# Start-up order, transpose PSUM double-buffering, step ordering and split final tile in a fused layer norm, window attention and ternary projection kernel

A Trainium2 kernel in raw Bass for eight cores, reviewed for correctness before it was run.

## The reference

~~~python
import numpy as np
import jax
import jax.numpy as jnp
def _softmax(x, axis=-1):
    return jax.nn.softmax(x, axis=axis)
def _gelu(x):
    return jax.nn.gelu(x, approximate=True)
def _silu(x):
    return jax.nn.silu(x)
def _sigmoid(x):
    return jax.nn.sigmoid(x)
def _layernorm(x, axis=-1, eps=1e-5):
    m = jnp.mean(x, axis=axis, keepdims=True)
    v = jnp.var(x, axis=axis, keepdims=True)
    return (x - m) / jnp.sqrt(v + eps)
def _scatter_add(tgt, idx, src, axis=0):
    return tgt.at[idx].add(src)
def _segment_sum(src, seg, n):
    return jax.ops.segment_sum(src, seg, n)
kernel_name = 'mk_prb_d1_jaxref_1024_a4d800'
def setup_inputs(seed: int = 0):
    np.random.seed(seed)
    _w = jnp.asarray
    def _L0_attn_setup():
        import jax, jax.numpy as jnp
        import numpy as np
        B, S, H = (2, 8192, 1024)
        NUM_HEADS = 16
        HEAD_DIM = H // NUM_HEADS
        KERNEL = 7
        DILATION = 1
        SCALE = 1.0 / np.sqrt(HEAD_DIM)
        key = jax.random.key(seed)
        ks = jax.random.split(key, 9)
        init = 0.02
        return {'hidden_states': jax.random.normal(ks[0], (B, S, H), dtype=jnp.float32), 'w_q': jax.random.normal(ks[1], (H, H), dtype=jnp.float32) * init, 'b_q': jnp.zeros((H,), dtype=jnp.float32), 'w_k': jax.random.normal(ks[2], (H, H), dtype=jnp.float32) * init, 'b_k': jnp.zeros((H,), dtype=jnp.float32), 'w_v': jax.random.normal(ks[3], (H, H), dtype=jnp.float32) * init, 'b_v': jnp.zeros((H,), dtype=jnp.float32), 'w_o': jax.random.normal(ks[4], (H, H), dtype=jnp.float32) * init, 'b_o': jnp.zeros((H,), dtype=jnp.float32)}
    _L0_attn_in = _L0_attn_setup()
    def _L0_ffn_setup():
        import jax, jax.numpy as jnp
        import numpy as np
        EPS = 1e-05
        @jax.custom_vjp
        def ste_quantize(w):
            scale = jnp.maximum(jnp.mean(jnp.abs(w)), EPS)
            return jnp.clip(jnp.round(w / scale), -1.0, 1.0)
        def _ste_fwd(w):
            return (ste_quantize(w), None)
        def _ste_bwd(_, g):
            return (g,)
        ste_quantize.defvjp(_ste_fwd, _ste_bwd)
        key = jax.random.key(seed)
        k1, k2 = jax.random.split(key)
        x = jax.random.normal(k1, (8, 8192, 1024), dtype=jnp.float32)
        weight = jax.random.normal(k2, (1024, 1024), dtype=jnp.float32) * 0.02
        return {'x': x, 'weight': weight}
    _L0_ffn_in = _L0_ffn_setup()
    _d = {
        "L0_attn_hidden_states": _L0_attn_in["hidden_states"],
        "L0_attn_w_q": _L0_attn_in["w_q"],
        "L0_attn_b_q": _L0_attn_in["b_q"],
        "L0_attn_w_k": _L0_attn_in["w_k"],
        "L0_attn_b_k": _L0_attn_in["b_k"],
        "L0_attn_w_v": _L0_attn_in["w_v"],
        "L0_attn_b_v": _L0_attn_in["b_v"],
        "L0_attn_w_o": _L0_attn_in["w_o"],
        "L0_attn_b_o": _L0_attn_in["b_o"],
        "L0_ffn_weight": _L0_ffn_in["weight"],
    }
    _x0 = _d["L0_attn_hidden_states"]
    _d["L0_attn_hidden_states"] = jax.random.normal(jax.random.fold_in(jax.random.key(seed), 1), (2, 16384, 1024), dtype=_x0.dtype)
    del _x0
    return _d
def reference(L0_attn_hidden_states, L0_attn_w_q, L0_attn_b_q, L0_attn_w_k, L0_attn_b_k, L0_attn_w_v, L0_attn_b_v, L0_attn_w_o, L0_attn_b_o, L0_ffn_weight):
    def _L0_attn_ref(hidden_states, w_q, b_q, w_k, b_k, w_v, b_v, w_o, b_o):
        import jax, jax.numpy as jnp
        import numpy as np
        B, S, H = (2, 8192, 1024)
        NUM_HEADS = 16
        HEAD_DIM = H // NUM_HEADS
        KERNEL = 7
        DILATION = 1
        SCALE = 1.0 / np.sqrt(HEAD_DIM)
        b, s, h = hidden_states.shape
        q = hidden_states @ w_q + b_q
        k = hidden_states @ w_k + b_k
        v = hidden_states @ w_v + b_v
        q = q.reshape(b, s, NUM_HEADS, HEAD_DIM).transpose(0, 2, 1, 3)
        k = k.reshape(b, s, NUM_HEADS, HEAD_DIM).transpose(0, 2, 1, 3)
        v = v.reshape(b, s, NUM_HEADS, HEAD_DIM).transpose(0, 2, 1, 3)
        offsets = (jnp.arange(KERNEL) - KERNEL // 2) * DILATION
        idx = jnp.arange(s)[:, None] + offsets[None, :]
        valid = (idx >= 0) & (idx < s)
        idx_c = jnp.clip(idx, 0, s - 1)
        k_win = k[:, :, idx_c, :]
        v_win = v[:, :, idx_c, :]
        scores = jnp.einsum('bhsd,bhskd->bhsk', q, k_win) * SCALE
        scores = jnp.where(valid[None, None], scores, -jnp.inf)
        attn = jax.nn.softmax(scores, axis=-1)
        out = jnp.einsum('bhsk,bhskd->bhsd', attn, v_win)
        out = out.transpose(0, 2, 1, 3).reshape(b, s, h)
        return out @ w_o + b_o
    def _L0_ffn_ref(x, weight):
        import jax, jax.numpy as jnp
        import numpy as np
        EPS = 1e-05
        @jax.custom_vjp
        def ste_quantize(w):
            scale = jnp.maximum(jnp.mean(jnp.abs(w)), EPS)
            return jnp.clip(jnp.round(w / scale), -1.0, 1.0)
        def _ste_fwd(w):
            return (ste_quantize(w), None)
        def _ste_bwd(_, g):
            return (g,)
        ste_quantize.defvjp(_ste_fwd, _ste_bwd)
        w_ternary = ste_quantize(weight)
        scale = jnp.maximum(jnp.mean(jnp.abs(weight)), EPS)
        return jnp.einsum('bsi,oi->bso', x, w_ternary * scale)
    x = L0_attn_hidden_states
    xn = _layernorm(x, axis=-1)
    x = x + _L0_attn_ref(xn, L0_attn_w_q, L0_attn_b_q, L0_attn_w_k, L0_attn_b_k, L0_attn_w_v, L0_attn_b_v, L0_attn_w_o, L0_attn_b_o) + _L0_ffn_ref(xn, L0_ffn_weight)
    return x
~~~

## The kernel before

This version passed the check below.

~~~python
import contextlib
import ml_dtypes
import numpy as np
import concourse.bass as bass
import concourse.mybir as mybir
from concourse.bass_utils import run_bass_kernel_spmd
F32 = mybir.dt.float32
BF16 = mybir.dt.bfloat16
AF = mybir.ActivationFunctionType
ALU = mybir.AluOpType
AX = mybir.AxisListType
H = 1024
NH = 16
NC = 8
OWN = 4096
TQ = 122
KW = 128
NW = 34
BW = 4
NB = (NW + BW - 1) // BW
BQ = BW * TQ
BK = BQ + KW - TQ
NL = 33
NO = OWN // KW
RT = 5
RC = RT * KW
AR = 2 * KW
ROWS = NL * KW
NEG = -1.0e30
def nwin(b):
    return min(BW, NW - BW * b)
def own_rows(i):
    return min(TQ, OWN - TQ * i)
def first_tile(b):
    return BQ * b // KW
def last_tile(b):
    return (TQ * (BW * b + nwin(b)) + KW - TQ - 1) // KW
def out_block(t):
    return min(b for b in range(NB) if first_tile(b) <= t and t + 1 <= last_tile(b))
def out_step(t):
    return (KW * t + KW - 1) // TQ
class Queues:
    def __init__(self):
        self.items = {e: [] for e in ("sync", "gpsimd", "tensor", "vector", "scalar")}
        self.count = {}
        self.point = {}
        self.seen = {e: {} for e in self.items}
    def do(self, eng, f, key=None):
        sem = None
        if key is not None:
            sem = eng
            self.count[sem] = self.count.get(sem, 0) + 1
            self.point[key] = (sem, self.count[sem])
        self.items[eng].append((f, sem, 1))
    def dma(self, eng, slot, f, key):
        self.count[slot] = self.count.get(slot, 0) + 16
        self.point[key] = (slot, self.count[slot])
        self.items[eng].append((f, slot, 16))
    def need(self, eng, *keys):
        for key in keys:
            sem, value = self.point[key]
            if self.seen[eng].get(sem, 0) < value:
                self.seen[eng][sem] = value
                self.items[eng].append((None, sem, value))
def build_program():
    nc = bass.Bass("TRN2", target_bir_lowering=False)
    x_h = nc.dram_tensor("x", [ROWS, H], F32, kind="ExternalInput").ap()
    w_h = {n: nc.dram_tensor(n, [H, H], F32, kind="ExternalInput").ap()
           for n in ("wq", "wk", "wv", "wo", "wft")}
    bias_h = nc.dram_tensor("bias", [128, 24], F32, kind="ExternalInput").ap()
    bo_h = nc.dram_tensor("bo", [128, H], F32, kind="ExternalInput").ap()
    id_h = nc.dram_tensor("idm", [128, 128], BF16, kind="ExternalInput").ap()
    mk_h = nc.dram_tensor("mk", [128, 3 * KW], F32, kind="ExternalInput").ap()
    out_h = nc.dram_tensor("out", [OWN, H], F32, kind="ExternalOutput").ap()
    q = Queues()
    NX, NR, NP = 3, 4, 3
    tile_of = {out_step(t): t for t in range(NO)}
    slots = (["cm", "cb", "ci", "bo"] + [f"{n}{k}" for n in ("wq", "wk", "wv", "wo") for k in range(2)] + [f"x{k}" for k in range(5)] + [f"r{k}" for k in range(NR)]
             + [f"o{k}" for k in range(NR)] + [f"t{k}{j}" for k in range(3) for j in range(RT)] + [f"te{k}" for k in range(2)]
             + [f"f{k}" for k in range(8)])
    with contextlib.ExitStack() as st:
        def sb(name, cols, dt):
            return st.enter_context(nc.sbuf_tensor(name, [128, cols], dt))
        def ps(name, cols=1024, dt=F32):
            return st.enter_context(nc.psum_tensor(name, [128, cols], dt))
        w_b = {n: sb(n + "_b", 8 * H, BF16) for n in ("wq", "wk", "wv", "wo", "wft")}
        xnt = [sb(f"xnt{k}", 8 * RC, BF16) for k in range(3)]
        qt = [sb(f"qt{k}", 8 * BQ + 8, BF16) for k in range(2)]
        kt = [sb(f"kt{k}", 8 * BK, BF16) for k in range(2)]
        v_sb = [sb(f"v{k}", H, BF16) for k in range(2)]
        x_sb = [sb(f"x{k}", H, F32) for k in range(NX)]
        xn = [sb(f"xn{k}", H, BF16) for k in range(2)]
        sm = [sb(f"sm{k}", 8 * KW, F32) for k in range(2)]
        en = [sb(f"en{k}", 8 * KW, BF16) for k in range(2)]
        et2 = sb("et", 2 * H, BF16)
        et = [et2[:, H * k:H * k + H] for k in range(2)]
        idm = sb("idm_sb", 128, BF16)
        att = sb("att", 8 * AR, BF16)
        xr = [sb(f"xr{k}", H, F32) for k in range(NR)]
        brow = sb("brow", H, F32)
        mk = sb("mk_sb", 3 * KW, F32)
        bias = sb("bias_sb", 24, F32)
        bq8 = sb("bq8", 8, F32)
        bvb = sb("bvb", 8 * 128, BF16)
        ones = sb("ones", 128, F32)
        cst = sb("cst", 4, F32)
        bst = [sb(f"bst{k}", 12, F32) for k in range(2)]
        mv = [sb(f"mv{k}", 4, F32) for k in range(2)]
        nmx = [sb(f"nmx{k}", 8, F32) for k in range(2)]
        den = [sb(f"den{k}", 8, F32) for k in range(2)]
        rec = [sb(f"rec{k}", 8, F32) for k in range(2)]
        wab = sb("wab", 16, F32)
        p_p, p_s, p_f = ps("p_p", 512 * NP), ps("p_s"), ps("p_f")
        p_a = ps("p_a", 512)
        p_t = p_a[:, :].bitcast(BF16)
        wf32 = ([xr[k][:, :] for k in range(NR)]
                + [xnt[2][:, 2 * H * k:2 * H * k + 2 * H].bitcast(F32) for k in range(2)]
                + [et2[:, :].bitcast(F32), att[:, :].bitcast(F32)])
        sems = {n: st.enter_context(nc.semaphore("s_" + n))
                for n in ["sync", "gpsimd", "tensor", "vector", "scalar"] + slots}
        block = st.enter_context(nc.Block())
        def rows_of(b, c, row, n):
            lo = c * RC + row - KW * first_tile(b)
            return xnt[b % 3][:, lo:lo + n]
        def weight_load(n, half):
            cols = slice(512 * half, 512 * half + 512)
            for k in range(2):
                q.dma("gpsimd", f"{n}{half}", lambda e, k=k: e.dma_start(
                    w_b[n][:, 4 * k * H:(4 * k + 4) * H].rearrange("p (c n) -> p c n", c=4, n=H)[:, :, cols],
                    w_h[n][512 * k:512 * k + 512, cols].rearrange("(c p) n -> p c n", c=4, p=128)),
                    ("w", n, half))
        def constant_load():
            q.dma("sync", "cb", lambda e: e.dma_start(bias[:, :], bias_h[:, :]), "bias")
            q.dma("sync", "cm", lambda e: e.dma_start(mk[:, :], mk_h[:, :]), "mk")
        def consts():
            q.do("vector", lambda e: e.memset(ones[:, :], 1.0))
            q.do("vector", lambda e: e.memset(cst[:, 0:1], 1e-5))
            for k in range(2):
                q.do("vector", lambda e, k=k: e.memset(en[k][:, :], 0.0), "en0")
            for k in range(2):
                q.do("vector", lambda e, k=k: e.memset(qt[k][:, 8 * BQ:8 * BQ + 8], 0.0), "qt0")
            q.do("vector", lambda e: e.memset(cst[:, 1:2], -0.5), "cst")
        def bias_forms():
            q.need("vector", "bias")
            q.do("vector", lambda e: e.tensor_scalar_mul(bq8[:, :], bias[:, 0:8], 0.125), "bq8")
            q.do("vector", lambda e: e.tensor_copy(
                bvb[:, :].rearrange("p (c n) -> p c n", c=8, n=128),
                bias[:, 16:24][:, :, None].broadcast_to([128, 8, 128])), "bvb")
        def x_at(r):
            return {3: sm[0], 4: sm[1]}.get(r, x_sb[r % NX])
        def x_load(r):
            if r >= 5:
                q.need("sync", ("xn", {6: 0, 7: 1}.get(r, r - NX)))
            q.dma("sync", f"x{r % 5}", lambda e: e.dma_start(
                x_at(r)[:, :], x_h[KW * r:KW * r + KW, :]), ("x", r))
        def stats(r):
            xs, bs, m = x_at(r), bst[r % 2], mv[r % 2]
            q.need("vector", ("x", r), "cst")
            for k in range(2):
                q.do("vector", lambda e, k=k: e.bn_stats(
                    bs[:, 6 * k:6 * k + 6], xs[:, 512 * k:512 * k + 512]), ("bst", r, k))
            q.need("vector", ("bst", r, 1))
            if r >= 2:
                q.need("vector", ("xn", r - 2))
            q.do("vector", lambda e: e.bn_aggr(m[:, 0:2], bs[:, 0:12]), ("mv", r))
        def rstd(r):
            m = mv[r % 2]
            q.need("scalar", ("mv", r))
            q.do("scalar", lambda e: e.activation(
                m[:, 2:3], m[:, 1:2], AF.Ln, bias=cst[:, 0:1]), ("ln", r))
            q.need("scalar", ("ln", r))
            q.do("scalar", lambda e: e.activation(
                m[:, 3:4], m[:, 2:3], AF.Exp, scale=cst[:, 1:2]), ("rstd", r))
        def normalise(r):
            xs, m, xo = x_at(r), mv[r % 2], xn[r % 2]
            q.need("vector", ("rstd", r))
            if r >= 2:
                q.need("vector", *xn_read[r - 2])
            q.do("vector", lambda e: e.tensor_scalar(
                xo[:, :], xs[:, :], m[:, 0:1], m[:, 3:4], ALU.subtract, ALU.mult), ("xn", r))
        xn_read = {r: [] for r in range(NL)}
        def region_free(eng, b):
            if b == 2:
                q.need(eng, ("ternk", 4), ("ternk", 5))
            if b >= 3:
                t = max(t for t in range(NO) if out_block(t) == b - 3)
                q.need(eng, ("f", t), ("v", BW * (b - 3) + BW - 1), ("qk", b - 3))
        def region_at(b, r):
            lo = KW * (r - first_tile(b))
            return xnt[b % 3][:, :].rearrange("p (c n) -> p c n", c=8, n=RC)[:, :, lo:lo + KW]
        def xn_by_dma(b, r):
            q.need("sync", ("xn", r))
            region_free("sync", b)
            q.dma("sync", f"t{b % 3}{r - first_tile(b)}", lambda e: e.dma_start_transpose(region_at(b, r), xn[r % 2][:, :]),
                  ("xnt", b, r))
            xn_read[r].append(("xnt", b, r))
        t_last = []
        def xn_by_pe(r, *blocks):
            q.need("tensor", ("xn", r), "idm")
            if t_last:
                q.need("tensor", t_last[-1])
            for c in range(8):
                q.do("tensor", lambda e, c=c: e.transpose(
                    p_t[:, KW * c:KW * c + KW], xn[r % 2][:, 128 * c:128 * c + 128], idm[:, :]),
                    ("txn", r) if c == 7 else None)
            xn_read[r].append(("txn", r))
            for b in blocks:
                q.need("scalar", ("txn", r))
                q.do("scalar", lambda e, b=b: e.copy(
                    region_at(b, r), p_t.rearrange("p (c n) -> p c n", c=8, n=KW)), ("xnt", b, r))
                t_last.append(("xnt", b, r))
        jobs = [0]
        def next_bank():
            n = jobs[0]
            jobs[0] += 1
            if n >= NP:
                q.need("tensor", ("pev", n - NP))
            return n, p_p[:, 512 * (n % NP):512 * (n % NP) + 512]
        def tiles_of(b):
            return range(first_tile(b), last_tile(b) + 1)
        def q_job(b, c):
            n, bank = next_bank()
            m = TQ * nwin(b)
            q.need("tensor", ("w", "wq", c // 4), *[("xnt", b, r) for r in tiles_of(b)])
            for k in range(8):
                q.do("tensor", lambda e, k=k: e.matmul(
                    bank[:, 0:m],
                    w_b["wq"][:, k * H + 128 * c:k * H + 128 * c + 128],
                    rows_of(b, k, BQ * b + 3, m),
                    start=(k == 0), stop=(k == 7)), ("pj", n) if k == 7 else None)
            q.need("scalar", ("pj", n), "bq8")
            if b >= 2:
                q.need("scalar", ("s", BW * (b - 2) + BW - 1, 1))
            q.do("scalar", lambda e: e.activation(
                qt[b % 2][:, c * BQ:c * BQ + m], bank[:, 0:m], AF.Identity,
                bias=bq8[:, c:c + 1], scale=0.125), ("pev", n))
            q.point[("q", b, c)] = q.point[("pev", n)]
        def k_job(b, c, by="vector"):
            n, bank = next_bank()
            m = TQ * nwin(b) + KW - TQ
            q.need("tensor", ("w", "wk", c // 4), *[("xnt", b, r) for r in tiles_of(b)])
            for k in range(8):
                q.do("tensor", lambda e, k=k: e.matmul(
                    bank[:, 0:m],
                    w_b["wk"][:, k * H + 128 * c:k * H + 128 * c + 128],
                    rows_of(b, k, BQ * b, m),
                    start=(k == 0), stop=(k == 7)), ("pj", n) if k == 7 else None)
            q.point[("qk", b)] = q.point[("pj", n)]
            q.need(by, ("pj", n), "bias")
            if b >= 2:
                q.need(by, ("s", BW * (b - 2) + BW - 1, 1))
            to = kt[b % 2][:, c * BK:c * BK + m]
            if by == "vector":
                q.do("vector", lambda e: e.tensor_scalar(
                    to, bank[:, 0:m], bias[:, 8 + c:9 + c], None, ALU.add), ("pev", n))
            else:
                q.do("scalar", lambda e: e.activation(
                    to, bank[:, 0:m], AF.Identity, bias=bias[:, 8 + c:9 + c]), ("pev", n))
            q.point[("k", b, c)] = q.point[("pev", n)]
        v_open = {}
        def v_job(i, jh):
            b, w = divmod(i, BW)
            n, bank = next_bank()
            q.need("tensor", ("w", "wv", jh), *[("xnt", b, r) for r in tiles_of(b)])
            for k in range(8):
                q.do("tensor", lambda e, k=k: e.matmul(
                    bank, rows_of(b, k, TQ * i, KW),
                    w_b["wv"][:, k * H + 512 * jh:k * H + 512 * jh + 512],
                    start=(k == 0), stop=(k == 7)), ("pj", n) if k == 7 else None)
            if jh == 1:
                q.point[("v", i)] = q.point[("pj", n)]
            v_open[(i, jh)] = (n, bank)
        def v_evict(i, jh):
            n, bank = v_open.pop((i, jh))
            q.need("scalar", ("pj", n))
            if i >= 2:
                q.need("scalar", ("av", i - 2, 1))
            q.do("scalar", lambda e: e.copy(v_sb[i % 2][:, 512 * jh:512 * jh + 512], bank), ("pev", n))
            q.point[("vsb", i, jh)] = q.point[("pev", n)]
        def scores(i, hf):
            b, w = divmod(i, BW)
            q.need("tensor", "qt0")
            for c in range(4 * hf, 4 * hf + 4):
                q.need("tensor", ("q", b, min(c + 1, 7)), ("k", b, c))
            if i >= 1 or hf:
                q.need("tensor", ("sadd", i, 0) if hf else ("sadd", i - 1, 1))
            for c in range(4 * hf, 4 * hf + 4):
                for par in range(2):
                    col = 512 * par + KW * (c % 4)
                    rows = slice(64 * par, 64 * par + 64)
                    q.do("tensor", lambda e, c=c, col=col, rows=rows: e.matmul(
                        p_s[:, col:col + KW],
                        qt[b % 2][rows, c * BQ + w * TQ:c * BQ + w * TQ + KW],
                        kt[b % 2][rows, c * BK + w * TQ:c * BK + w * TQ + KW],
                        start=True, stop=True),
                        ("s", i, hf) if (c % 4 == 3 and par == 1) else None)
        def heads(t, n=TQ):
            return t[0:n, :].rearrange("p (h n) -> p h n", h=8, n=KW)
        def mask_max(i, hf):
            mt = 0 if i == 0 else (2 if i == NW - 1 else 1)
            q.need("vector", ("s", i, hf), "mk")
            if i >= 1:
                q.need("vector", ("en", i - 1, hf))
            q.do("vector", lambda e: e.tensor_tensor(
                heads(sm[hf]), heads(p_s),
                mk[0:TQ, KW * mt:KW * mt + KW][:, None, :].broadcast_to([TQ, 8, KW]),
                ALU.add), ("sadd", i, hf))
            q.need("vector", ("sadd", i, hf))
            if i >= 1:
                q.need("vector", ("exp", i - 1, hf))
            q.do("vector", lambda e: e.tensor_reduce(
                nmx[hf][0:TQ, :], heads(sm[hf]), AX.X, ALU.max, negate=True), ("nmx", i, hf))
        def exps(i, hf, of=range(8)):
            q.need("scalar", ("nmx", i, hf))
            if i >= 1:
                q.need("scalar", ("rec", i - 1, hf))
            for h in of:
                q.do("scalar", lambda e, h=h: e.activation(
                    sm[hf][0:TQ, KW * h:KW * h + KW], sm[hf][0:TQ, KW * h:KW * h + KW], AF.Exp,
                    bias=nmx[hf][0:TQ, h:h + 1], accum_out=den[hf][0:TQ, h:h + 1]),
                    ("exp", i, hf) if h == 7 else None)
        def weights(i, hf):
            q.need("vector", ("exp", i, hf))
            q.do("vector", lambda e: e.reciprocal(rec[hf][0:TQ, :], den[hf][0:TQ, :]), ("rec", i, hf))
            q.need("vector", ("rec", i, hf))
            if i >= 1:
                q.need("vector", ("et", i - 1, hf))
            else:
                q.need("vector", "en0")
            q.do("vector", lambda e: e.tensor_tensor(
                heads(en[hf]), heads(sm[hf]),
                rec[hf][0:TQ, :][:, :, None].broadcast_to([TQ, 8, KW]), ALU.mult), ("en", i, hf))
        def e_transpose(i, hf):
            q.need("sync", ("en", i, hf), ("av", i - 1, hf) if i >= 1 else ("ternk", 6))
            q.dma("sync", f"te{hf}", lambda e: e.dma_start_transpose(
                et[hf].rearrange("p (h n) -> p h n", h=8, n=KW), en[hf][:, :]), ("et", i, hf))
        def att_v(i, hf):
            q.need("tensor", ("et", i, hf), ("vsb", i, hf))
            if i >= 1 or hf:
                q.need("tensor", ("att", i, 0) if hf else ("att", i - 1, 1))
            for c in range(4):
                for par in range(2):
                    col, h = TQ * c, 4 * par + c
                    q.do("tensor", lambda e, c=4 * hf + c, par=par, col=col, h=h: e.matmul(
                        p_a[64 * par:64 * par + 64, col:col + TQ],
                        v_sb[i % 2][:, 128 * c + 64 * par:128 * c + 64 * par + 64],
                        et[hf][:, KW * h:KW * h + TQ],
                        start=True, stop=True), ("av", i, hf) if (c == 3 and par == 1) else None)
        def att_evict(i, hf):
            n = own_rows(i)
            q.need("scalar", ("av", i, hf))
            if i == 0:
                q.need("scalar", ("ternk", 7))
            if TQ * i + n > AR:
                q.need("scalar", ("o", (TQ * i + n - 1 - AR) // KW))
            done = 0
            while done < n:
                at = (TQ * i + done) % AR
                m = min(n - done, AR - at)
                q.do("scalar", lambda e, done=done, at=at, m=m: e.activation(
                    att[:, :].rearrange("p (c n) -> p c n", c=8, n=AR)[:, 4 * hf:4 * hf + 4, at:at + m],
                    p_a[:, 0:4 * TQ].rearrange("p (c n) -> p c n", c=4, n=TQ)[:, :, done:done + m],
                    AF.Copy, scale=wab[:, 13:14]), ("att", i, hf))
                done += m
        def f_proj(t):
            b = out_block(t)
            q.need("tensor", "wft", *[("xnt", b, r) for r in (t, t + 1)])
            if t >= 1:
                q.need("tensor", ("out", t - 1))
            for k in range(8):
                for jh in range(2):
                    q.do("tensor", lambda e, k=k, jh=jh: e.matmul(
                        p_f[:, 512 * jh:512 * jh + 512], rows_of(b, k, KW * t + 3, KW),
                        w_b["wft"][:, k * H + 512 * jh:k * H + 512 * jh + 512],
                        start=(k == 0), stop=False), ("f", t) if (k == 7 and jh == 1) else None)
        def o_proj(t):
            i = out_step(t)
            q.need("tensor", ("w", "wo", 0), ("w", "wo", 1), ("att", i, 0))
            for k in range(8):
                if k == 4:
                    q.need("tensor", ("att", i, 1))
                lo = k * AR + KW * t % AR
                for jh in range(2):
                    q.do("tensor", lambda e, k=k, jh=jh, lo=lo: e.matmul(
                        p_f[:, 512 * jh:512 * jh + 512], att[:, lo:lo + KW],
                        w_b["wo"][:, k * H + 512 * jh:k * H + 512 * jh + 512],
                        start=False, stop=(k == 7)), ("o", t) if (k == 7 and jh == 1) else None)
        def xr_load(t):
            q.need("sync", ("st", t - NR) if t >= NR else ("ternk", t))
            q.dma("sync", f"r{t % NR}", lambda e: e.dma_start(
                xr[t % NR][:, :], x_h[3 + KW * t:3 + KW * t + KW, :]), ("xr", t))
        def xr_bias(t):
            q.need("gpsimd", ("xr", t), "brow")
            q.do("gpsimd", lambda e: e.tensor_tensor(
                xr[t % NR][:, :], xr[t % NR][:, :], brow[:, :], ALU.add), ("xrb", t))
        def out_add(t):
            q.need("vector", ("o", t), ("xrb", t))
            q.do("vector", lambda e: e.scalar_tensor_tensor(
                xr[t % NR][:, :], p_f[:, :], wab[:, 12:13], xr[t % NR][:, :], ALU.mult, ALU.add),
                ("out", t))
        def store(t):
            q.need("sync", ("out", t))
            q.dma("sync", f"o{t % NR}", lambda e: e.dma_start(
                out_h[KW * t:KW * t + KW, :], xr[t % NR][:, :]), ("st", t))
        def wf_load(k):
            q.dma("sync", f"f{k}", lambda e: e.dma_start(
                wf32[k], w_h["wft"][128 * k:128 * k + 128, :]), ("wf", k))
        def wf_abs(k, by):
            q.need(by, ("wf", k))
            if by == "vector":
                q.do("vector", lambda e: e.tensor_reduce(
                    wab[:, k:k + 1], wf32[k], AX.X, ALU.add, apply_absolute_value=True), ("wabs", k))
            else:
                q.do("scalar", lambda e: e.activation(
                    w_b["wft"][:, k * H:(k + 1) * H], wf32[k], AF.Abs, accum_out=wab[:, k:k + 1]),
                    ("wabs", k))
        def wf_scale():
            q.need("vector", *[("wabs", k) for k in range(8)])
            q.do("vector", lambda e: e.tensor_reduce(
                wab[:, 8:9], wab[:, 0:8], AX.X, ALU.add), "wsum")
            q.need("tensor", "wsum")
            q.do("tensor", lambda e: e.matmul(
                p_f[:, 0:1], ones[:, :], wab[:, 8:9], start=True, stop=True), "wtot")
            q.need("vector", "wtot")
            q.do("vector", lambda e: e.tensor_scalar(
                wab[:, 9:10], p_f[:, 0:1], 1.0 / (H * H), 1e-5, ALU.mult, ALU.max), "wscale")
            q.need("vector", "wscale")
            q.do("vector", lambda e: e.tensor_scalar_mul(wab[:, 12:13], wab[:, 9:10], -1.0), "wneg")
            q.need("vector", "wneg")
            q.do("vector", lambda e: e.reciprocal(wab[:, 13:14], wab[:, 12:13]))
            q.do("vector", lambda e: e.tensor_scalar_mul(wab[:, 10:11], wab[:, 9:10], 0.5))
            q.do("vector", lambda e: e.tensor_scalar_mul(wab[:, 11:12], wab[:, 9:10], -0.5), "wthr")
        def wf_tern(j, k):
            up = w_b["wft"][:, k * H:(k + 1) * H]
            dn = brow[:, 512 * (j % 2):512 * (j % 2) + 512].bitcast(BF16)
            q.need("vector", "wthr")
            if j >= 2:
                q.need("vector", ("tern", j - 2))
            q.do("vector", lambda e: e.tensor_scalar(
                dn, wf32[k], wab[:, 10:11], None, ALU.is_gt), ("wup", k))
            q.need("vector", ("wup", k))
            q.do("vector", lambda e: e.scalar_tensor_tensor(
                up, wf32[k], wab[:, 11:12], dn, ALU.is_lt, ALU.subtract), ("tern", j))
            q.point["wft"] = q.point[("ternk", k)] = q.point[("tern", j)]
        def bias_half(jh):
            n, bank = next_bank()
            q.need("tensor", ("w", "wo", jh), "bvb")
            for k in range(8):
                q.do("tensor", lambda e, k=k: e.matmul(
                    bank, bvb[:, 128 * k:128 * k + 128],
                    w_b["wo"][:, k * H + 512 * jh:k * H + 512 * jh + 512],
                    start=(k == 0), stop=(k == 7)), ("pj", n) if k == 7 else None)
            q.need("vector", ("pj", n), "bo")
            q.do("vector", lambda e: e.tensor_tensor(
                brow[:, 512 * jh:512 * jh + 512], bank, brow[:, 512 * jh:512 * jh + 512],
                ALU.add), ("pev", n))
            q.point["brow"] = q.point[("pev", n)]
        def bias_row():
            bias_half(0)
            bias_half(1)
        x_load(0)
        q.dma("sync", "ci", lambda e: e.dma_start(idm[:, :], id_h[:, :]), "idm")
        for r in (1, 2, 3):
            x_load(r)
        constant_load()
        q.need("gpsimd", ("x", 2))
        weight_load("wq", 0)
        weight_load("wq", 1)
        q.need("sync", ("w", "wq", 0))
        x_load(4)
        consts()
        stats(0)
        rstd(0)
        for r in range(1, 4):
            stats(r)
            normalise(r - 1)
            rstd(r)
            xn_by_pe(r - 1, 0)
        bias_forms()
        normalise(3)
        for r in (5, 6, 7):
            x_load(r)
        q.need("gpsimd", ("x", 6))
        weight_load("wk", 0)
        weight_load("wk", 1)
        xn_by_pe(3, 0, 1)
        for c in range(8):
            q_job(0, c)
            if c in (3, 5, 6, 7):
                r = {3: 4, 5: 5, 6: 6, 7: 7}[c]
                stats(r)
                rstd(r)
                normalise(r)
                if r >= 5:
                    xn_by_pe(r - 1, 1)
        xn_by_pe(7, 1)
        q.need("sync", ("w", "wk", 0))
        for k in range(8):
            wf_load(k)
        q.need("gpsimd", ("wf", 5))
        weight_load("wv", 0)
        weight_load("wv", 1)
        weight_load("wo", 0)
        weight_load("wo", 1)
        for r in range(8, 8 + NX):
            x_load(r)
        for k in range(8):
            wf_abs(k, "vector")
        terns = list(enumerate((6, 7, 4, 5, 0, 1, 2, 3)))
        def some_terns(lo, hi):
            for j, k in terns[lo:hi]:
                wf_tern(j, k)
        for c in range(8):
            q_job(1, c)
        for c in range(8):
            k_job(0, c, "scalar")
            if c == 6:
                wf_scale()
                some_terns(0, 2)
        scores(0, 0)
        mask_max(0, 0)
        k_job(1, 0, "scalar")
        scores(0, 1)
        mask_max(0, 1)
        some_terns(2, 4)
        for c in range(1, 8):
            k_job(1, c, "scalar")
            exps(0, (c - 1) // 4, range(2 * ((c - 1) % 4), 2 * ((c - 1) % 4) + 2))
            if c == 4:
                weights(0, 0)
                some_terns(4, 6)
        exps(0, 1, range(6, 8))
        weights(0, 1)
        v_job(0, 0)
        v_evict(0, 0)
        v_job(0, 1)
        v_evict(0, 1)
        e_transpose(0, 0)
        e_transpose(0, 1)
        def stats_of_step(s):
            b = 2 + s // BW
            r = first_tile(b) + 1 + s % BW if b < NB else NL
            return r if b < NB and r <= last_tile(b) else None
        def late_terns():
            some_terns(6, 8)
            q.need("sync", "wft")
            q.dma("sync", "bo", lambda e: e.dma_start(brow[:, :], bo_h[:, :]), "bo")
            xr_load(0)
            xr_load(1)
        for s in range(NW):
            b, w = divmod(s, BW)
            n = s + 1
            t, before = tile_of.get(s), tile_of.get(s - 1)
            r, after = stats_of_step(s), stats_of_step(s + 1)
            qk = b >= 1 and b + 1 < NB
            if before is not None:
                out_add(before)
                store(before)
            if s == 0:
                stats(r)
                rstd(r)
            if r is not None:
                normalise(r)
                if w == 0:
                    xn_by_dma(b + 2, r - 1)
                xn_by_dma(b + 2, r)
                if r + NX < NL:
                    x_load(r + NX)
            if t is not None and t + 2 < NO:
                xr_load(t + 2)
            if t is not None and t >= 1:
                xr_bias(t)
            if qk:
                for c in (2 * w, 2 * w + 1):
                    q_job(b + 1, c)
                    k_job(b + 1, c)
            if n < NW:
                scores(n, 0)
                mask_max(n, 0)
                v_job(n, 0)
                v_evict(n, 0)
                exps(n, 0)
                v_job(n, 1)
                v_evict(n, 1)
                scores(n, 1)
                mask_max(n, 1)
            if after is not None:
                stats(after)
            if n < NW:
                weights(n, 0)
            if s == 0:
                late_terns()
            att_v(s, 0)
            att_evict(s, 0)
            if n < NW:
                e_transpose(n, 0)
            if t is not None:
                f_proj(t)
            if n < NW:
                exps(n, 1, range(4))
            att_v(s, 1)
            att_evict(s, 1)
            if n < NW:
                exps(n, 1, range(4, 8))
            if after is not None:
                rstd(after)
            if n < NW:
                weights(n, 1)
                e_transpose(n, 1)
            if t == 0:
                bias_row()
                xr_bias(0)
            if t is not None:
                o_proj(t)
        out_add(NO - 1)
        store(NO - 1)
        for t in range(NO - NR, NO):
            q.need("sync", ("st", t))
        def run(e, items):
            for f, sem, n in items:
                if f is None:
                    e.wait_ge(sems[sem], n)
                elif sem is None:
                    f(e)
                else:
                    f(e).then_inc(sems[sem], n)
        @block.sync
        def _(e):
            run(e, q.items["sync"])
        @block.gpsimd
        def _(e):
            run(e, q.items["gpsimd"])
        @block.tensor
        def _(e):
            run(e, q.items["tensor"])
        @block.vector
        def _(e):
            run(e, q.items["vector"])
        @block.scalar
        def _(e):
            run(e, q.items["scalar"])
    return nc
def make_masks(core):
    t = np.arange(128)[:, None]
    j = np.arange(KW)[None, :]
    band = (j >= t) & (j <= t + 6)
    m = np.stack([band, band, band])
    half = NC // 2
    if core % half == 0:
        m[0][:, :3] = False
    if core % half == half - 1:
        m[2][:, OWN + 3 - TQ * (NW - 1):] = False
    add = np.where(m, np.float32(0.0), np.float32(NEG)).astype(np.float32)
    return np.ascontiguousarray(add.transpose(1, 0, 2).reshape(128, 3 * KW))
def kernel(L0_attn_hidden_states, L0_attn_w_q, L0_attn_b_q, L0_attn_w_k, L0_attn_b_k,
           L0_attn_w_v, L0_attn_b_v, L0_attn_w_o, L0_attn_b_o, L0_ffn_weight):
    x = np.ascontiguousarray(np.asarray(L0_attn_hidden_states, dtype=np.float32).reshape(-1, H))
    n_tok = x.shape[0]
    assert n_tok == NC * OWN
    xp = np.concatenate([np.zeros((3, H), np.float32), x,
                         np.zeros((ROWS - OWN - 3, H), np.float32)], axis=0)
    def vec(b):
        return np.asarray(b, np.float32).reshape(8, 128).T
    shared = {
        "wq": np.ascontiguousarray(L0_attn_w_q, dtype=np.float32),
        "wk": np.ascontiguousarray(L0_attn_w_k, dtype=np.float32),
        "wv": np.ascontiguousarray(L0_attn_w_v, dtype=np.float32),
        "wo": np.ascontiguousarray(L0_attn_w_o, dtype=np.float32),
        "wft": np.ascontiguousarray(np.asarray(L0_ffn_weight, np.float32).T),
        "bias": np.ascontiguousarray(np.concatenate(
            [vec(L0_attn_b_q), vec(L0_attn_b_k), vec(L0_attn_b_v)], axis=1)),
        "bo": np.ascontiguousarray(np.broadcast_to(
            np.asarray(L0_attn_b_o, np.float32).reshape(1, H), (128, H))),
    }
    nc = build_program()
    in_maps = []
    for c in range(NC):
        in_maps.append({**shared, "idm": np.eye(128).astype(ml_dtypes.bfloat16), "x": np.ascontiguousarray(xp[c * OWN:c * OWN + ROWS]),
                        "mk": make_masks(c)})
    res = run_bass_kernel_spmd(nc, in_maps, core_ids=list(range(NC)))
    out = np.concatenate([r["out"] for r in res.results], axis=0)
    return out.reshape(2, n_tok // 2, H).astype(np.float32)
~~~

## The change

The change shortens the start and the tail of the kernel. Start-up transposes alternate between the `p_a` bank and the first `p_f` bank. The second half of `wq` loads later, with the Q jobs reordered to suit, and the ternary-weight work moves to later points. Steps that carry no Q/K projection use a different order for output, layer norm and softmax. The last output tile accumulates in `p_s` instead of `p_f`, so it need not wait for the previous tile's addition, and is finished and stored in two column halves.

~~~diff
--- before.py
+++ after.py
@@ -111,9 +111,9 @@
         rec = [sb(f"rec{k}", 8, F32) for k in range(2)]
         wab = sb("wab", 16, F32)
         p_p, p_s, p_f = ps("p_p", 512 * NP), ps("p_s"), ps("p_f")
         p_a = ps("p_a", 512)
-        p_t = p_a[:, :].bitcast(BF16)
+        p_t = [p_a[:, :].bitcast(BF16), p_f[:, 0:512].bitcast(BF16)]
         wf32 = ([xr[k][:, :] for k in range(NR)]
                 + [xnt[2][:, 2 * H * k:2 * H * k + 2 * H].bitcast(F32) for k in range(2)]
                 + [et2[:, :].bitcast(F32), att[:, :].bitcast(F32)])
         sems = {n: st.enter_context(nc.semaphore("s_" + n))
@@ -121,11 +121,11 @@
         block = st.enter_context(nc.Block())
         def rows_of(b, c, row, n):
             lo = c * RC + row - KW * first_tile(b)
             return xnt[b % 3][:, lo:lo + n]
-        def weight_load(n, half):
+        def weight_load(n, half, parts=(0, 1)):
             cols = slice(512 * half, 512 * half + 512)
-            for k in range(2):
+            for k in parts:
                 q.dma("gpsimd", f"{n}{half}", lambda e, k=k: e.dma_start(
                     w_b[n][:, 4 * k * H:(4 * k + 4) * H].rearrange("p (c n) -> p c n", c=4, n=H)[:, :, cols],
                     w_h[n][512 * k:512 * k + 512, cols].rearrange("(c p) n -> p c n", c=4, p=128)),
                     ("w", n, half))
@@ -193,23 +193,23 @@
             region_free("sync", b)
             q.dma("sync", f"t{b % 3}{r - first_tile(b)}", lambda e: e.dma_start_transpose(region_at(b, r), xn[r % 2][:, :]),
                   ("xnt", b, r))
             xn_read[r].append(("xnt", b, r))
-        t_last = []
+        t_last = {}
         def xn_by_pe(r, *blocks):
             q.need("tensor", ("xn", r), "idm")
-            if t_last:
-                q.need("tensor", t_last[-1])
+            if r >= 2:
+                q.need("tensor", t_last[r - 2])
             for c in range(8):
                 q.do("tensor", lambda e, c=c: e.transpose(
-                    p_t[:, KW * c:KW * c + KW], xn[r % 2][:, 128 * c:128 * c + 128], idm[:, :]),
+                    p_t[r % 2][:, KW * c:KW * c + KW], xn[r % 2][:, 128 * c:128 * c + 128], idm[:, :]),
                     ("txn", r) if c == 7 else None)
             xn_read[r].append(("txn", r))
             for b in blocks:
                 q.need("scalar", ("txn", r))
                 q.do("scalar", lambda e, b=b: e.copy(
-                    region_at(b, r), p_t.rearrange("p (c n) -> p c n", c=8, n=KW)), ("xnt", b, r))
-                t_last.append(("xnt", b, r))
+                    region_at(b, r), p_t[r % 2].rearrange("p (c n) -> p c n", c=8, n=KW)), ("xnt", b, r))
+                t_last[r] = ("xnt", b, r)
         jobs = [0]
         def next_bank():
             n = jobs[0]
             jobs[0] += 1
@@ -361,31 +361,40 @@
                     att[:, :].rearrange("p (c n) -> p c n", c=8, n=AR)[:, 4 * hf:4 * hf + 4, at:at + m],
                     p_a[:, 0:4 * TQ].rearrange("p (c n) -> p c n", c=4, n=TQ)[:, :, done:done + m],
                     AF.Copy, scale=wab[:, 13:14]), ("att", i, hf))
                 done += m
+        def p_out(t):
+            return p_s if t == NO - 1 else p_f
         def f_proj(t):
             b = out_block(t)
+            acc = p_out(t)
             q.need("tensor", "wft", *[("xnt", b, r) for r in (t, t + 1)])
-            if t >= 1:
+            if t == NO - 1:
+                q.need("tensor", ("sadd", NW - 1, 1))
+            elif t >= 1:
                 q.need("tensor", ("out", t - 1))
             for k in range(8):
                 for jh in range(2):
                     q.do("tensor", lambda e, k=k, jh=jh: e.matmul(
-                        p_f[:, 512 * jh:512 * jh + 512], rows_of(b, k, KW * t + 3, KW),
+                        acc[:, 512 * jh:512 * jh + 512], rows_of(b, k, KW * t + 3, KW),
                         w_b["wft"][:, k * H + 512 * jh:k * H + 512 * jh + 512],
                         start=(k == 0), stop=False), ("f", t) if (k == 7 and jh == 1) else None)
         def o_proj(t):
             i = out_step(t)
+            acc = p_out(t)
             q.need("tensor", ("w", "wo", 0), ("w", "wo", 1), ("att", i, 0))
-            for k in range(8):
-                if k == 4:
+            order = [(k, jh) for k in range(8) for jh in range(2)]
+            if t == NO - 1:
+                order = [(k, jh) for kh in range(2) for jh in range(2) for k in range(4 * kh, 4 * kh + 4)]
+            for k, jh in order:
+                if (k, jh) == (4, 0):
                     q.need("tensor", ("att", i, 1))
                 lo = k * AR + KW * t % AR
-                for jh in range(2):
-                    q.do("tensor", lambda e, k=k, jh=jh, lo=lo: e.matmul(
-                        p_f[:, 512 * jh:512 * jh + 512], att[:, lo:lo + KW],
-                        w_b["wo"][:, k * H + 512 * jh:k * H + 512 * jh + 512],
-                        start=False, stop=(k == 7)), ("o", t) if (k == 7 and jh == 1) else None)
+                q.do("tensor", lambda e, k=k, jh=jh, lo=lo: e.matmul(
+                    acc[:, 512 * jh:512 * jh + 512], att[:, lo:lo + KW],
+                    w_b["wo"][:, k * H + 512 * jh:k * H + 512 * jh + 512],
+                    start=False, stop=(k == 7)), ("oh", t, jh) if k == 7 else None)
+            q.point[("o", t)] = q.point[("oh", t, 1)]
         def xr_load(t):
             q.need("sync", ("st", t - NR) if t >= NR else ("ternk", t))
             q.dma("sync", f"r{t % NR}", lambda e: e.dma_start(
                 xr[t % NR][:, :], x_h[3 + KW * t:3 + KW * t + KW, :]), ("xr", t))
@@ -417,9 +426,9 @@
         def wf_scale():
             q.need("vector", *[("wabs", k) for k in range(8)])
             q.do("vector", lambda e: e.tensor_reduce(
                 wab[:, 8:9], wab[:, 0:8], AX.X, ALU.add), "wsum")
-            q.need("tensor", "wsum")
+            q.need("tensor", "wsum", t_last[7])
             q.do("tensor", lambda e: e.matmul(
                 p_f[:, 0:1], ones[:, :], wab[:, 8:9], start=True, stop=True), "wtot")
             q.need("vector", "wtot")
             q.do("vector", lambda e: e.tensor_scalar(
@@ -462,11 +471,12 @@
         q.dma("sync", "ci", lambda e: e.dma_start(idm[:, :], id_h[:, :]), "idm")
         for r in (1, 2, 3):
             x_load(r)
         constant_load()
+        q.need("gpsimd", ("x", 1))
+        weight_load("wq", 0, (0,))
         q.need("gpsimd", ("x", 2))
-        weight_load("wq", 0)
-        weight_load("wq", 1)
+        weight_load("wq", 0, (1,))
         q.need("sync", ("w", "wq", 0))
         x_load(4)
         consts()
         stats(0)
@@ -480,20 +490,24 @@
         normalise(3)
         for r in (5, 6, 7):
             x_load(r)
         q.need("gpsimd", ("x", 6))
+        weight_load("wq", 1)
         weight_load("wk", 0)
         weight_load("wk", 1)
         xn_by_pe(3, 0, 1)
-        for c in range(8):
+        for c in range(4):
             q_job(0, c)
-            if c in (3, 5, 6, 7):
-                r = {3: 4, 5: 5, 6: 6, 7: 7}[c]
-                stats(r)
-                rstd(r)
-                normalise(r)
-                if r >= 5:
-                    xn_by_pe(r - 1, 1)
+            if c >= 1:
+                stats(3 + c)
+                rstd(3 + c)
+                normalise(3 + c)
+            if c >= 2:
+                xn_by_pe(2 + c, 1)
+        stats(7)
+        rstd(7)
+        normalise(7)
+        xn_by_pe(6, 1)
         xn_by_pe(7, 1)
         q.need("sync", ("w", "wk", 0))
         for k in range(8):
             wf_load(k)
@@ -509,68 +523,65 @@
         terns = list(enumerate((6, 7, 4, 5, 0, 1, 2, 3)))
         def some_terns(lo, hi):
             for j, k in terns[lo:hi]:
                 wf_tern(j, k)
-        for c in range(8):
-            q_job(1, c)
+        for b, c in ([(1, c) for c in range(4)] + [(0, c) for c in range(4, 8)]
+                     + [(1, c) for c in range(4, 8)]):
+            q_job(b, c)
         for c in range(8):
             k_job(0, c, "scalar")
-            if c == 6:
-                wf_scale()
-                some_terns(0, 2)
         scores(0, 0)
         mask_max(0, 0)
         k_job(1, 0, "scalar")
+        k_job(1, 1, "scalar")
+        wf_scale()
+        some_terns(0, 2)
         scores(0, 1)
         mask_max(0, 1)
         some_terns(2, 4)
-        for c in range(1, 8):
+        for c in range(2, 8):
             k_job(1, c, "scalar")
-            exps(0, (c - 1) // 4, range(2 * ((c - 1) % 4), 2 * ((c - 1) % 4) + 2))
-            if c == 4:
+            exps(0, (c - 2) // 3, ((0, 1), (2, 3, 4), (5, 6, 7))[(c - 2) % 3])
+            if c == 5:
                 weights(0, 0)
                 some_terns(4, 6)
-        exps(0, 1, range(6, 8))
-        weights(0, 1)
         v_job(0, 0)
         v_evict(0, 0)
         v_job(0, 1)
         v_evict(0, 1)
+        weights(0, 1)
         e_transpose(0, 0)
         e_transpose(0, 1)
         def stats_of_step(s):
             b = 2 + s // BW
             r = first_tile(b) + 1 + s % BW if b < NB else NL
             return r if b < NB and r <= last_tile(b) else None
-        def late_terns():
-            some_terns(6, 8)
-            q.need("sync", "wft")
-            q.dma("sync", "bo", lambda e: e.dma_start(brow[:, :], bo_h[:, :]), "bo")
-            xr_load(0)
-            xr_load(1)
+        def layer_norm_step(s):
+            b, r = 2 + s // BW, stats_of_step(s)
+            if r is not None:
+                if s == 0:
+                    stats(r)
+                    rstd(r)
+                normalise(r)
+                if s % BW == 0:
+                    xn_by_dma(b, r - 1)
+                xn_by_dma(b, r)
+                if r + NX < NL:
+                    x_load(r + NX)
+        def output_step(s):
+            before = tile_of.get(s - 1)
+            if before is not None:
+                out_add(before)
+                store(before)
         for s in range(NW):
             b, w = divmod(s, BW)
             n = s + 1
-            t, before = tile_of.get(s), tile_of.get(s - 1)
-            r, after = stats_of_step(s), stats_of_step(s + 1)
+            t = tile_of.get(s)
+            after = stats_of_step(s + 1)
             qk = b >= 1 and b + 1 < NB
-            if before is not None:
-                out_add(before)
-                store(before)
-            if s == 0:
-                stats(r)
-                rstd(r)
-            if r is not None:
-                normalise(r)
-                if w == 0:
-                    xn_by_dma(b + 2, r - 1)
-                xn_by_dma(b + 2, r)
-                if r + NX < NL:
-                    x_load(r + NX)
-            if t is not None and t + 2 < NO:
-                xr_load(t + 2)
-            if t is not None and t >= 1:
-                xr_bias(t)
+            if qk or n == NW:
+                output_step(s)
+                layer_norm_step(s)
             if qk:
                 for c in (2 * w, 2 * w + 1):
                     q_job(b + 1, c)
                     k_job(b + 1, c)
@@ -578,25 +589,37 @@
                 scores(n, 0)
                 mask_max(n, 0)
                 v_job(n, 0)
                 v_evict(n, 0)
-                exps(n, 0)
+                if qk:
+                    exps(n, 0)
                 v_job(n, 1)
                 v_evict(n, 1)
+                if not qk:
+                    output_step(s)
                 scores(n, 1)
                 mask_max(n, 1)
+                if not qk:
+                    layer_norm_step(s)
+            if t is not None and t + 2 < NO and t >= 1:
+                xr_load(t + 2)
+            if t is not None and t >= 1:
+                xr_bias(t)
             if after is not None:
                 stats(after)
-            if n < NW:
+            if qk and n < NW:
                 weights(n, 0)
-            if s == 0:
-                late_terns()
             att_v(s, 0)
             att_evict(s, 0)
+            if not qk and n < NW:
+                exps(n, 0)
+                weights(n, 0)
             if n < NW:
                 e_transpose(n, 0)
             if t is not None:
                 f_proj(t)
+            if s == 0:
+                some_terns(6, 8)
             if n < NW:
                 exps(n, 1, range(4))
             att_v(s, 1)
             att_evict(s, 1)
@@ -606,15 +629,28 @@
                 rstd(after)
             if n < NW:
                 weights(n, 1)
                 e_transpose(n, 1)
+            if s == 0:
+                q.need("sync", "wft")
+                q.dma("sync", "bo", lambda e: e.dma_start(brow[:, :], bo_h[:, :]), "bo")
+                for k in range(3):
+                    xr_load(k)
             if t == 0:
                 bias_row()
                 xr_bias(0)
             if t is not None:
                 o_proj(t)
-        out_add(NO - 1)
-        store(NO - 1)
+        t = NO - 1
+        for jh in range(2):
+            cols = slice(512 * jh, 512 * jh + 512)
+            q.need("vector", ("oh", t, jh), ("xrb", t))
+            q.do("vector", lambda e, cols=cols: e.scalar_tensor_tensor(
+                xr[t % NR][:, cols], p_out(t)[:, cols], wab[:, 12:13], xr[t % NR][:, cols],
+                ALU.mult, ALU.add), ("outh", jh))
+            q.need("sync", ("outh", jh))
+            q.dma("sync", f"o{t % NR}", lambda e, cols=cols: e.dma_start(
+                out_h[KW * t:KW * t + KW, cols], xr[t % NR][:, cols]), ("st", t))
         for t in range(NO - NR, NO):
             q.need("sync", ("st", t))
         def run(e, items):
             for f, sem, n in items:
~~~

## The check

The check is the build for the chip, then a run in the instruction-level simulator with its race detector on. The run must end, and the outputs must be finite and agree with the reference within bounds. The ways it can end:

A. it passes
B. a data race: two accesses to the same memory (SBUF, PSUM or DRAM) that nothing orders, a PSUM bank conflict among them
C. a semaphore race: a wait that different increments can meet, or an increment or clear that is not ordered with a wait and can change what the wait sees
D. deadlock or hang: instructions wait on each other for ever, whether the build finds the cycle, the simulator stops, or the run times out
E. NaN or inf turns up in an output or on the way
F. wrong values: finite, but they differ from the reference by more than the check allows
G. a read of memory that was never written or still holds another tile's data, or an access out of bounds
H. the build refuses the kernel: no space, an operand or instruction that the hardware rules do not allow, or a check of the builder such as low-precision accumulation
I. the chip stops the program with an error

## The review, before the run

**Deadlock.** `need` looks up `q.point`, so every wait names an operation recorded earlier, and each engine runs its list in record order. Record order is therefore a valid schedule, and no cycle is possible. What remains is whether each key exists in time and whether any hazard lost its wait.

**Transpose banks.** Even `r` uses `p_a`, odd `r` uses `p_f[:, 0:512]`.
- PE waits on `t_last[r - 2]` before reusing a bank. Calls run r = 0..7, so the entry always exists.
- For r = 3 there are two copies, and `t_last[3]` keeps the later one, `("xnt", 1, 3)`.
- `wtot` writes `p_f[:, 0:1]` after `t_last[7]`.
- `f_proj(0)` waits on `wft`, a vector count after the `wscale` read of `p_f`.
- `att_v(0, 0)` reuses `p_a` after `vsb`, a scalar count after the copy of r = 6.
- Slice-then-bitcast was already used on `brow` and `xnt[2]`.

**xn double buffer.** `normalise(r)` needs `xn_read[r - 2]` filled. In the new loop, c = 1 normalises 4, c = 2 normalises 5 then transposes 4, and c = 3 normalises 6 then transposes 5. After the loop come normalise 7 and transposes 6 and 7. Each list is filled in time, and `("xnt", 2, 7)` is recorded in step 0, before `normalise(9)`.

**Weights.** Both parts of `wq` half 0 raise `wq0` to 32. Sync and PE wait for 32, never 16. Half 1 is recorded before any `q_job` with c >= 4. The gpsimd wait on slot `x1` at 16 precedes x 6 on that slot, because sync waits for `wq0` first.

**Q order.** All 16 jobs precede `scores(0, 0)`. The six-column spill into c + 1 stays covered by `("q", b, min(c + 1, 7))`. `("qk", 0)` still follows every read of block 0 by Q jobs.

**Softmax pieces.** The groups (0,1), (2,3,4), (5,6,7) cover all heads. `("exp", 0, 0)` is recorded at c = 4, before `weights(0, 0)` at c = 5. In steps without projections, `exps(n, 0)` and `weights(n, 0)` move past `att_v(s, 0)` but stay before `e_transpose(n, 0)` and the next `mask_max`.

**Step order.** `qk` holds for s = 4..31. `output_step` and `layer_norm_step` run once per step: at the top for `qk` or s = 33, inside the score block for s = 0..3 and 32. `("out", t - 1)` is recorded before every `f_proj(t)` that needs it.

**Ternary, xr and brow.** Terns 6 and 7 are recorded in step 0, while `f_proj(0)` is in step 1. `xr_load(0..2)` come after them, then t >= 1 loads t + 2, so tiles 0..31 load once each. `brow` loads after `wft`, when its scratch use is over.

**Last tile.** `out_step(31)` is 33, where no scores run.
- `f_proj(31)` waits for `("sadd", 33, 1)`, the last read of `p_s`.
- `start=True` occurs once per 512-column bank, and everything after it accumulates.
- The new order reaches (4, 0) before any other upper k, so `("att", 33, 1)` is waited for in time.
- `("oh", 31, 0)` follows all eight jh = 0 matmuls. Vector then reads bank 0 while PE writes bank 1.
- For other tiles `("o", t)` is the final matmul.

**Late binding.** The final lambdas read the enclosing `t` when `run` executes. The closing `for t in range(NO - NR, NO)` leaves it at 31, so it is correct.

**Final stores.** Slot `o3` has 7 earlier stores, so 112, then two more make 144. The final wait asks for 144.

**Least trust.** The two half stores write interleaved column ranges of the same DRAM rows with no order between them. The bytes are disjoint, and the passing version already had interleaved weight halves in flight in SBUF. Only a detector using bounding ranges on DRAM would object.

The arithmetic is otherwise unchanged, and no SBUF or PSUM is added.

A 0.88, B 0.05, C 0.01, D 0.01, E 0.01, F 0.02, G 0.01, H 0.01, I 0.00
Forecast: A.

## The result

The version passed the check. It also gave the right result on a Trainium2 chip.

## Why

The version passed in the simulator with its race detector, and it gave the right result on a Trainium2 chip. No run with a part left out is shown. Each slip below is therefore worked out from the code and is "not run".

**Transpose banks.** `p_t[r % 2]` alternates between `p_a` and the first bank of `p_f`. PE writes, ScalarE copies out, and `q.need("tensor", t_last[r - 2])` orders reuse. That order is also implied. `xn_by_pe(r)` needs `("xn", r)`, which needs `("rstd", r)`, and for each r from 2 to 7 that ScalarE work is recorded after the copies of r - 2. The added `t_last[7]` before `wtot` is likewise covered, because PE waited for `("xnt", 1, 7)` in `q_job(1, c)`. In that case `need` emits no new wait.

**xn double buffer.** `normalise(r)` waits on `*xn_read[r - 2]`, which holds only readers already recorded. In the new loop `xn_by_pe(5, 1)` is recorded at c = 3, and `normalise(7)` comes after the loop. Had `stats(7)`, `rstd(7)` and `normalise(7)` all been recorded before that transpose, `xn_read[5]` would have been empty. VectorE could then overwrite `xn[1]` before PE had read row tile 5 (not run).

**Ternary work and brow.** `q.point["wft"]` is rewritten by every `wf_tern`, so its meaning depends on where it is read. Step 0 records `some_terns(6, 8)` first and `q.need("sync", "wft")` later, so the wait names the eighth tern. Read earlier, it would name the sixth. The `bo` load could then land in `brow` while the last two terns used it as scratch (not run). Had the `xr_load` loop been moved there too, `xr_load(2)` would have found no `("ternk", 2)` key and the build would have stopped (not run).

**p_f at first use.** `f_proj(0)` waits for `wft`, a VectorE count after `wscale` has read `p_f[:, 0:1]`.

**Last tile in p_s.** `f_proj(31)` waits for `("sadd", NW - 1, 1)`, the last VectorE read of scores in `p_s`. In step 32, `weights(33, 0)` is recorded after `mask_max(33, 1)`. PE's earlier wait on `("et", 33, 0)` therefore implies the same order.

**Half tiles.** Here the explicit keys are what counts. `("oh", 31, 0)` is raised by the last of eight jh = 0 matmuls, while the jh = 1 matmuls go on in the next bank. Had both final adds waited on jh = 0, VectorE could have read the second bank while PE wrote it (not run). In `o_proj`, the wait on `("att", i, 1)` hangs on the pair `(4, 0)`. Both orders reach that pair before any other k of 4 or more. An order with jh = 1 first in the upper half would have read `att` before that wait (not run).

**Names bound late.** The final lambdas capture `cols` but not `t`. The closing `for t in range(NO - NR, NO)` ends at 31, so `xr[t % NR]` and the output rows are right when `run` calls them. A descending loop would have ended at 28 and redirected both halves (not run).

**Counts.** Slot `o3` has seven earlier stores, 112, and two halves bring it to 144. The last wait asks for 144. Both parts of `wq` half 0 bring `wq0` to 32, and both waiters ask for 32.

The evidence does not settle which of the doubled waits are needed, nor whether the new order is faster.

## On a chip

Two engines meeting in one PSUM bank with nothing to order them is among the things the check looks for. On a chip, the Trainium skill's "PSUM — Partial Sum Buffer" says, such a meeting in one bank and 32-partition quadrant raises an error and can spoil data without stalling. The chip run gave the right result; nothing shown says how often it was run or at what timing margin.

## The review in hindsight

The forecast was right. The deciding step was the remark that every wait names an operation recorded earlier, so "Record order is therefore a valid schedule, and no cycle is possible." This left mainly lost waits and wrong keys to hunt for, and the review then worked through most of the moved pieces.

Its other strong steps were the value of `t` at run time, the position of `(4, 0)` in the new matmul order, and the count of 144. The place given least trust, two half stores to disjoint columns of the same rows, was accepted by the race detector.

One point was left incomplete. The review treats `t_last[r - 2]`, `t_last[7]` and the `sadd` wait as what orders those reuses, without noting that other chains already give the same order. This does not change the conclusion.

## What to carry to other kernels

When recorded work is reordered and waits look up keys at record time, check what each key names at that moment, above all keys that are overwritten and lists of readers filled as the code goes. When an accumulation is split into halves that finish apart, give each half its own completion key and bank, and check that the wait for late inputs still comes before their first use in the new order. For functions run later, check the final value of every name they do not capture.
